# A runtime sortedness check on the edge list and a conditional counting sort ahead of the per-block edge walk

A Trainium2 kernel in raw Bass, reviewed for correctness before it was run.

## The reference

~~~python
import numpy as np
import jax
import jax.numpy as jnp
def _softmax(x, axis=-1):
    return jax.nn.softmax(x, axis=axis)
def _gelu(x):
    return jax.nn.gelu(x, approximate=True)
def _silu(x):
    return jax.nn.silu(x)
def _sigmoid(x):
    return jax.nn.sigmoid(x)
def _layernorm(x, axis=-1, eps=1e-05):
    m = jnp.mean(x, axis=axis, keepdims=True)
    v = jnp.var(x, axis=axis, keepdims=True)
    return (x - m) / jnp.sqrt(v + eps)
def _scatter_add(tgt, idx, src, axis=0):
    return tgt.at[idx].add(src)
def _segment_sum(src, seg, n):
    return jax.ops.segment_sum(src, seg, n)
kernel_name = 'mk_gnn_preln_d1_gnn_r8_7851a4'
def setup_inputs(seed: int=0):
    np.random.seed(seed)
    _w = jnp.asarray
    def _rec_inputs():
        import jax
        import jax.numpy as jnp
        _gk = jax.random.key(seed)
        x = -0.000202 + 1 * jax.random.normal(jax.random.fold_in(_gk, 1), (12500, 128), jnp.float32)
        src = jax.random.randint(jax.random.fold_in(_gk, 2), (200000,), 0, 12500, jnp.int32)
        dst = jnp.minimum((12500 * jax.random.uniform(jax.random.fold_in(_gk, 3), (200000,)) ** 2.0).astype(jnp.int32), 99999)
        _o = jnp.argsort(dst, stable=True)
        src = src[_o]
        dst = dst[_o]
        return (x, src, dst)
    x, src, dst = _rec_inputs()
    def _L0_gnn_setup():
        import jax, jax.numpy as jnp
        import numpy as np
        N, E = (6250, 100000)
        IN_C, HID, OUT_C = (128, 256, 128)
        EPS = 1e-05
        def _sage_conv(x, src, dst, Wl, bl, Wr):
            agg = jax.ops.segment_sum(x[src], dst, num_segments=x.shape[0])
            deg = jax.ops.segment_sum(jnp.ones_like(dst, dtype=x.dtype), dst, num_segments=x.shape[0])
            mean = agg / jnp.maximum(deg, 1.0)[:, None]
            return mean @ Wl + bl + x @ Wr
        def _batchnorm(x, g, b):
            m = jnp.mean(x, axis=0)
            v = jnp.mean((x - m) ** 2, axis=0)
            return (x - m) * jax.lax.rsqrt(v + EPS) * g + b
        key = jax.random.key(seed)
        ks = jax.random.split(key, 16)
        x = jax.random.normal(ks[0], (N, IN_C), dtype=jnp.float32)
        edge_index = jax.random.randint(ks[1], (2, E), 0, N, dtype=jnp.int64)
        def lin(k, fan_in, fan_out):
            bound = 1.0 / np.sqrt(fan_in)
            return jax.random.uniform(k, (fan_in, fan_out), jnp.float32, -bound, bound)
        return {'x': x, 'edge_index': edge_index, 'Wl0': lin(ks[2], IN_C, HID), 'bl0': jnp.zeros((HID,), jnp.float32), 'Wr0': lin(ks[3], IN_C, HID), 'g0': jnp.ones((HID,), jnp.float32), 'b0': jnp.zeros((HID,), jnp.float32), 'Wl1': lin(ks[4], HID, HID), 'bl1': jnp.zeros((HID,), jnp.float32), 'Wr1': lin(ks[5], HID, HID), 'g1': jnp.ones((HID,), jnp.float32), 'b1': jnp.zeros((HID,), jnp.float32), 'Wl2': lin(ks[6], HID, OUT_C), 'bl2': jnp.zeros((OUT_C,), jnp.float32), 'Wr2': lin(ks[7], HID, OUT_C)}
    _L0_gnn_all = _L0_gnn_setup()
    _L0_gnn_in = {k: v for k, v in _L0_gnn_all.items() if k in ('Wl0', 'bl0', 'Wr0', 'g0', 'b0', 'Wl1', 'bl1', 'Wr1', 'g1', 'b1', 'Wl2', 'bl2', 'Wr2')}
    del _L0_gnn_all
    return {'x': x, 'src': src, 'dst': dst, 'L0_gnn_Wl0': _L0_gnn_in['Wl0'], 'L0_gnn_bl0': _L0_gnn_in['bl0'], 'L0_gnn_Wr0': _L0_gnn_in['Wr0'], 'L0_gnn_g0': _L0_gnn_in['g0'], 'L0_gnn_b0': _L0_gnn_in['b0'], 'L0_gnn_Wl1': _L0_gnn_in['Wl1'], 'L0_gnn_bl1': _L0_gnn_in['bl1'], 'L0_gnn_Wr1': _L0_gnn_in['Wr1'], 'L0_gnn_g1': _L0_gnn_in['g1'], 'L0_gnn_b1': _L0_gnn_in['b1'], 'L0_gnn_Wl2': _L0_gnn_in['Wl2'], 'L0_gnn_bl2': _L0_gnn_in['bl2'], 'L0_gnn_Wr2': _L0_gnn_in['Wr2']}
def reference(x, src, dst, L0_gnn_Wl0, L0_gnn_bl0, L0_gnn_Wr0, L0_gnn_g0, L0_gnn_b0, L0_gnn_Wl1, L0_gnn_bl1, L0_gnn_Wr1, L0_gnn_g1, L0_gnn_b1, L0_gnn_Wl2, L0_gnn_bl2, L0_gnn_Wr2):
    import jax
    import jax.numpy as jnp
    def _L0_gnn_ref(x, edge_index, Wl0, bl0, Wr0, g0, b0, Wl1, bl1, Wr1, g1, b1, Wl2, bl2, Wr2):
        import jax, jax.numpy as jnp
        import numpy as np
        N, E = (6250, 100000)
        IN_C, HID, OUT_C = (128, 256, 128)
        EPS = 1e-05
        def _sage_conv(x, src, dst, Wl, bl, Wr):
            agg = jax.ops.segment_sum(x[src], dst, num_segments=x.shape[0])
            deg = jax.ops.segment_sum(jnp.ones_like(dst, dtype=x.dtype), dst, num_segments=x.shape[0])
            mean = agg / jnp.maximum(deg, 1.0)[:, None]
            return mean @ Wl + bl + x @ Wr
        def _batchnorm(x, g, b):
            m = jnp.mean(x, axis=0)
            v = jnp.mean((x - m) ** 2, axis=0)
            return (x - m) * jax.lax.rsqrt(v + EPS) * g + b
        src, dst = (edge_index[0], edge_index[1])
        h = _sage_conv(x, src, dst, Wl0, bl0, Wr0)
        h = jax.nn.relu(_batchnorm(h, g0, b0))
        h = _sage_conv(h, src, dst, Wl1, bl1, Wr1)
        h = jax.nn.relu(_batchnorm(h, g1, b1))
        return _sage_conv(h, src, dst, Wl2, bl2, Wr2)
    edge_index = jnp.stack([src, dst])
    h = jnp.maximum(_layernorm(x, axis=-1), 0.0)
    x = x + _L0_gnn_ref(h, edge_index, L0_gnn_Wl0, L0_gnn_bl0, L0_gnn_Wr0, L0_gnn_g0, L0_gnn_b0, L0_gnn_Wl1, L0_gnn_bl1, L0_gnn_Wr1, L0_gnn_g1, L0_gnn_b1, L0_gnn_Wl2, L0_gnn_bl2, L0_gnn_Wr2)
    return x
_drawn_inputs = setup_inputs
def setup_inputs(seed=0):
    import zlib
    import numpy as np
    out = dict(_drawn_inputs(seed))
    spreads = {'L0_gnn_bl0': (0.0, 0.1),
     'L0_gnn_g0': (1.0, 0.2),
     'L0_gnn_b0': (0.0, 0.1),
     'L0_gnn_bl1': (0.0, 0.1),
     'L0_gnn_g1': (1.0, 0.2),
     'L0_gnn_b1': (0.0, 0.1),
     'L0_gnn_bl2': (0.0, 0.1)}
    factors = {}
    for name, (base, spread) in spreads.items():
        noise = np.random.default_rng([zlib.crc32(name.encode()), seed]).standard_normal(out[name].shape)
        drawn = base * np.exp(spread * noise) if base else spread * noise
        out[name] = jnp.asarray(drawn.astype(out[name].dtype))
    for name, factor in factors.items():
        out[name] = (out[name] * factor).astype(out[name].dtype)
    return out
~~~

## The kernel before

This version passed the check below.

~~~python
import concourse.bass as bass
from concourse import mybir
from contextlib import ExitStack
P = 128
NODES = 12500
EDGES = 200000
IN_C, HID, OUT_C = 128, 256, 128
EPS = 1e-5
BLOCKS = -(-NODES // P)
PADDED = BLOCKS * P
LAST_ROWS = NODES - (BLOCKS - 1) * P
TILES = -(-EDGES // P)
WALK = TILES + BLOCKS - 1
KCH = -(-WALK // P)
STEPS = KCH * P
HALF = 8
PER_IT = 2 * HALF
ITERS = STEPS // PER_IT
TAB_ROWS = STEPS
PAD_EDGES = TAB_ROWS * P - EDGES
NO_NODE = 1 << 20
CH = 2 * P
CHUNKS = PADDED // CH
LAST_COLS = NODES - (CHUNKS - 1) * CH
def gnn_kernel(nc, x, src, dst, Wl0, bl0, Wr0, g0, b0, Wl1, bl1, Wr1, g1, b1, Wl2, bl2, Wr2, out):
    f32 = mybir.dt.float32
    i32 = mybir.dt.int32
    u32 = mybir.dt.uint32
    ALU = mybir.AluOpType
    ACT = mybir.ActivationFunctionType
    ds = bass.ds
    ctx = ExitStack()
    with ctx:
        def sb(name, shape, dt=f32):
            return ctx.enter_context(nc.sbuf_tensor(name, shape, dt))
        def sem(name):
            return ctx.enter_context(nc.semaphore(name))
        def dram(name, shape, dt=f32):
            return nc.dram_tensor(name, shape, dt, kind="Internal").ap()
        src_tab = dram("src_tab", [TAB_ROWS, P], i32)
        dst_tab = dram("dst_tab", [TAB_ROWS, P], i32)
        block_dram = dram("block_dram", [STEPS], i32)
        table = [dram("table0", [PADDED, IN_C]), dram("table1", [PADDED, HID]), dram("table2", [PADDED, OUT_C])]
        big = sb("big", [P, 3, PADDED])
        ring = sb("ring", [P, PER_IT, HID])
        onehot = sb("onehot", [P, PER_IT, P])
        idx_all = sb("idx_all", [P, STEPS], i32)
        rel_all = sb("rel_all", [P, STEPS])
        block_row = sb("block_row", [1, STEPS], i32)
        idx_now = sb("idx_now", [P, 2, HALF], i32)
        w0 = sb("w0", [P, 2, HID])
        w1 = sb("w1", [P, 2, 2, HID])
        w2 = sb("w2", [P, 2, 2 * OUT_C])
        cols = sb("cols", [P, 6, 2])
        bl2_all = sb("bl2_all", [P, OUT_C])
        iota_row = sb("iota_row", [P, P])
        part_col = sb("part_col", [P, 1])
        ident = sb("ident", [P, P])
        ones = sb("ones", [P, P])
        zeros = sb("zeros", [P, 1, CH])
        block_end = sb("block_end", [P, BLOCKS - 1])
        block_no = sb("block_no", [P, BLOCKS - 1])
        step_no = sb("step_no", [P, KCH])
        pads = sb("pads", [P, 2, P], i32)
        firsts = sb("firsts", [P, KCH], i32)
        firsts_f = sb("firsts_f", [P, KCH])
        ends = sb("ends", [P, BLOCKS - 1])
        block_of = sb("block_of", [P, KCH])
        first_node = sb("first_node", [P, KCH])
        first_node_i = sb("first_node_i", [P, KCH], i32)
        tile_no = sb("tile_no", [P, KCH], i32)
        stats = sb("stats", [P, 2 * CHUNKS, 6])
        rstd = sb("rstd", [P, BLOCKS])
        bn_mv = sb("bn_mv", [P, 2, 2])
        bn_scale = sb("bn_scale", [P, 2])
        bn_shift = sb("bn_shift", [P, 2])
        bn_tmp = sb("bn_tmp", [P, 2])
        row_stage = ring[:, 0:4, :].rearrange("p (u j) c -> p u j c", u=2)
        h_stage = ring[:, 8:12, :].rearrange("p (u j) c -> p u j c", u=2)
        src_nat = big[:, 2, 0:STEPS].bitcast(i32)
        dst_nat = big[:, 2, STEPS:2 * STEPS].bitcast(i32)
        src_f = big[:, 2, 2 * STEPS:3 * STEPS]
        rel_f = big[:, 2, 3 * STEPS:4 * STEPS]
        starts_below = big[:, 2, 4 * STEPS:4 * STEPS + KCH * (BLOCKS - 1)].rearrange("p (c b) -> p c b", c=KCH)
        below = big[:, 2, 6 * STEPS:6 * STEPS + KCH * (BLOCKS - 1)].rearrange("p (c b) -> p c b", c=KCH)
        res = big[:, 0, :].rearrange("p (b f) -> p b f", f=OUT_C)
        scratch = 6 * STEPS + KCH * (BLOCKS - 1)
        mv = big[:, 2, scratch:scratch + 2 * BLOCKS].rearrange("p (b s) -> p b s", s=2)
        nbias = big[:, 2, scratch + 2 * BLOCKS:scratch + 3 * BLOCKS]
        x_nat = big[:, 1, :].rearrange("p (b f) -> p b f", f=IN_C)
        ps = ctx.enter_context(nc.psum_tensor("ps", [P, 8, 512], f32))
        s_const = sem("s_const")
        s_pads = sem("s_pads")
        s_weights = sem("s_weights")
        s_x = sem("s_x")
        s_tabs = sem("s_tabs")
        s_firsts = sem("s_firsts")
        s_cmp = sem("s_cmp")
        s_counts = sem("s_counts")
        s_ids = sem("s_ids")
        s_brow_out = sem("s_brow_out")
        s_brow = sem("s_brow")
        s_nat = sem("s_nat")
        s_natf = sem("s_natf")
        s_edgeT = sem("s_edgeT")
        s_edges = sem("s_edges")
        s_dve = sem("s_dve")
        s_lnst = sem("s_lnst")
        s_var = sem("s_var")
        s_sd = sem("s_sd")
        s_lncoef = sem("s_lncoef")
        s_h0 = sem("s_h0")
        s_h0T = sem("s_h0T")
        s_h0ev = sem("s_h0ev")
        s_h0_out = [sem(f"s_h0_out{u}") for u in range(2)]
        s_tables = sem("s_tables")
        s_zero = sem("s_zero")
        s_idx = sem("s_idx")
        s_half = sem("s_half")
        s_rows = [sem(f"s_rows{h}") for h in range(2)]
        s_hot = sem("s_hot")
        s_sum = sem("s_sum")
        s_acc = sem("s_acc")
        s_mean = sem("s_mean")
        s_inv = sem("s_inv")
        s_zmm = sem("s_zmm")
        s_z = sem("s_z")
        s_bnst = sem("s_bnst")
        s_bnvar = sem("s_bnvar")
        s_bnsd = sem("s_bnsd")
        s_bn = sem("s_bn")
        s_h = sem("s_h")
        s_rowmm = sem("s_rowmm")
        s_selfmm = sem("s_selfmm")
        s_rowev = sem("s_rowev")
        s_selfev = sem("s_selfev")
        s_row_out = [sem(f"s_row_out{u}") for u in range(2)]
        s_h2 = sem("s_h2")
        s_pmm = sem("s_pmm")
        s_pev = sem("s_pev")
        s_p_out = [sem(f"s_p_out{u}") for u in range(2)]
        s_x2 = [sem(f"s_x2{u}") for u in range(2)]
        s_x2b = sem("s_x2b")
        s_r2 = sem("s_r2")
        s_out = sem("s_out")
        EVEN, ODD = (CHUNKS + 1) // 2, CHUNKS // 2
        def each_chunk(eng, body, peeled=1):
            for t in range(peeled):
                body(2 * t, 0, t)
                body(2 * t + 1, 1, t)
            with eng.Fori(peeled, CHUNKS // 2) as t:
                for u in range(2):
                    body(t * 2 + u, u, t)
            body(CHUNKS - 1, 0, CHUNKS // 2)
        def wait(eng, s, value):
            if not isinstance(value, int) or value > 0:
                eng.wait_ge(s, value)
        def last_chunk(n):
            return isinstance(n, int) and n == CHUNKS - 1
        block = ctx.enter_context(nc.Block())
        @block.sync
        def _(sp):
            flat = [tab.rearrange("t e -> (t e)") for tab in (src_tab, dst_tab)]
            for tab, edges in zip(flat, (src, dst)):
                sp.dma_start(tab[0:EDGES].rearrange("(a n) -> a n", a=16),
                             edges.rearrange("(a n) -> a n", a=16)).then_inc(s_tabs, 16)
            full = PAD_EDGES // P
            left = PAD_EDGES - full * P
            sp.wait_ge(s_pads, 3)
            for k, tab in enumerate(flat):
                sp.dma_start(tab[EDGES:EDGES + full * P].rearrange("(a n) -> a n", n=P),
                             pads[0:full, k, :]).then_inc(s_tabs, 16)
                sp.dma_start(tab[EDGES + full * P:EDGES + full * P + left].rearrange("(a n) -> a n", a=1),
                             pads[0:1, k, 0:left]).then_inc(s_tabs, 16)
            xb = x[0:(BLOCKS - 1) * P, :].rearrange("(b p) f -> p b f", p=P)
            sp.dma_start(x_nat[:, 0:BLOCKS - 1, :], xb).then_inc(s_x, 16)
            sp.dma_start(x_nat[0:LAST_ROWS, BLOCKS - 1, :], x[(BLOCKS - 1) * P:NODES, :]).then_inc(s_x, 16)
            sp.wait_ge(s_tabs, 16 * 6)
            with nc.allow_non_contiguous_dma(reason="one word of each tile"):
                sp.dma_start(firsts[:, :], dst_tab[:, 0].rearrange("(c p) -> p c", p=P)).then_inc(s_firsts, 16)
            sp.wait_ge(s_ids, 1)
            with nc.allow_non_contiguous_dma(reason="one word a step"):
                sp.dma_start(block_dram.rearrange("(c p) -> p c", p=P), first_node_i[:, :]).then_inc(s_brow_out, 16)
            sp.wait_ge(s_brow_out, 16)
            sp.dma_start(block_row[0:1, :], block_dram.rearrange("(a n) -> a n", a=1)).then_inc(s_brow, 16)
            tb0 = table[0].rearrange("(b p) f -> p b f", p=P)
            def store_h0(n, u, t):
                sp.wait_ge(s_h0, (n + 1) * 2)
                sp.dma_start(tb0[:, ds(n * 2, 2), :],
                             h_stage[:, u].rearrange("p j c -> p (j c)")[:, 0:CH].rearrange("p (j f) -> p j f", j=2)
                             ).then_inc(s_h0_out[u], 16)
            each_chunk(sp, store_h0)
            sp.wait_ge(s_h0_out[0], 16 * EVEN)
            sp.wait_ge(s_h0_out[1], 16 * ODD)
            sp.sem_inc(s_tables, 1)
            tb1 = table[1].rearrange("(b p) f -> p b f", p=P)
            def store_1(n, u, t):
                sp.wait_ge(s_rowev, n + 1)
                sp.dma_start(tb1[:, ds(n * 2, 2), :], row_stage[:, u]).then_inc(s_row_out[u], 16)
            each_chunk(sp, store_1)
            sp.wait_ge(s_row_out[0], 16 * EVEN)
            sp.wait_ge(s_row_out[1], 16 * ODD)
            sp.sem_inc(s_tables, 1)
            sp.wait_ge(s_sum, 2 + 2 * 2 * ITERS)
            tb2 = table[2].rearrange("(b p) f -> p b f", p=P)
            def load_x_store_2(n, u, t):
                wait(sp, s_r2, n - 1)
                if last_chunk(n):
                    sp.dma_start(row_stage[:, u, 1, 0:P], x[n * CH:n * CH + P, :]).then_inc(s_x2[u], 16)
                    sp.dma_start(row_stage[0:LAST_ROWS, u, 1, P:2 * P], x[n * CH + P:NODES, :]).then_inc(s_x2[u], 16)
                else:
                    sp.dma_start(row_stage[:, u, 1, :].rearrange("p (j f) -> p j f", j=2),
                                 x[ds(n * CH, CH), :].rearrange("(j p) f -> p j f", p=P)).then_inc(s_x2[u], 16)
                sp.wait_ge(s_pev, n + 1)
                sp.dma_start(tb2[:, ds(n * 2, 2), :],
                             row_stage[:, u, 0, :].rearrange("p (j f) -> p j f", j=2)).then_inc(s_p_out[u], 16)
            each_chunk(sp, load_x_store_2)
            sp.wait_ge(s_p_out[0], 16 * EVEN)
            sp.wait_ge(s_p_out[1], 16 * ODD)
            sp.sem_inc(s_tables, 1)
            sp.wait_ge(s_acc, PER_IT + 3 * PER_IT * ITERS)
            body_rows = (BLOCKS - 1) * P
            sp.dma_start(out[0:body_rows, :].rearrange("(b p) f -> p b f", p=P),
                         res[:, 0:BLOCKS - 1, :]).then_inc(s_out, 16)
            sp.dma_start(out[body_rows:NODES, :], res[0:LAST_ROWS, BLOCKS - 1, :]).then_inc(s_out, 16)
            sp.wait_ge(s_out, 32)
        @block.gpsimd
        def _(pool):
            pool.memset(pads[:, 0, :], 0).then_inc(s_pads, 1)
            pool.memset(pads[:, 1, :], NO_NODE).then_inc(s_pads, 1)
            pool.memset(x_nat[:, BLOCKS - 1, :], 0.0).then_inc(s_pads, 1)
            f = dict(allow_small_or_imprecise_dtypes=True)
            pool.iota(iota_row[:, :], [[1, P]], base=0, channel_multiplier=0, **f).then_inc(s_const, 1)
            pool.iota(part_col[:, :], [[0, 1]], base=0, channel_multiplier=1, **f).then_inc(s_const, 1)
            pool.iota(block_end[:, :], [[P, BLOCKS - 1]], base=P, channel_multiplier=0, **f).then_inc(s_const, 1)
            pool.iota(block_no[:, :], [[1, BLOCKS - 1]], base=0, channel_multiplier=0, **f).then_inc(s_const, 1)
            pool.iota(step_no[:, :], [[P, KCH]], base=0, channel_multiplier=1, **f).then_inc(s_const, 1)
            pool.memset(ones[:, :], 1.0).then_inc(s_const, 1)
            pool.memset(zeros[:, :, :], 0.0).then_inc(s_const, 1)
            pool.wait_ge(s_ids, 1)
            for c in range(KCH):
                for tab, nat in ((src_tab, src_nat), (dst_tab, dst_nat)):
                    pool.indirect_dma_start(
                        out=nat[:, c * P:(c + 1) * P], out_offset=None, in_=tab[:, :],
                        in_offset=bass.IndirectOffsetOnAxis(ap=tile_no[:, c:c + 1].bitcast(u32), axis=0),
                    ).then_inc(s_nat, 16)
            for layer in range(3):
                width = table[layer].shape[1]
                pool.wait_ge(s_tables, layer + 1)
                with pool.Fori(0, ITERS) as i:
                    for h in range(2):
                        pool.wait_ge(s_idx, i * 2 + (2 * ITERS * layer + h + 1))
                        pool.sem_inc(s_half, 1)
                        for j in range(HALF):
                            pool.indirect_dma_start(
                                out=ring[:, h * HALF + j, 0:width], out_offset=None, in_=table[layer][:, :],
                                in_offset=bass.IndirectOffsetOnAxis(ap=idx_now[:, h, j:j + 1].bitcast(u32), axis=0),
                            ).then_inc(s_rows[h], 16)
        @block.scalar
        def _(act):
            for k, w in enumerate((Wl0, Wr0)):
                act.dma_start(w0[:, k, :], w).then_inc(s_weights, 16)
            for k, w in enumerate((Wl1, Wr1)):
                act.dma_start(w1[:, k], w.rearrange("(k p) n -> p k n", p=P)).then_inc(s_weights, 16)
            for k, w in enumerate((Wl2, Wr2)):
                act.dma_start(w2[:, :, k * OUT_C:(k + 1) * OUT_C],
                              w.rearrange("(k p) n -> p k n", p=P)).then_inc(s_weights, 16)
            with nc.allow_non_contiguous_dma(reason="vectors over the features"):
                for k, v in enumerate((bl0, g0, b0, bl1, g1, b1)):
                    act.dma_start(cols[:, k, :], v.rearrange("(m p) -> p m", p=P)).then_inc(s_weights, 16)
            act.dma_start(bl2_all[:, :], bl2.rearrange("(a n) -> a n", a=1).to_broadcast([P, OUT_C])).then_inc(s_weights, 16)
            act.wait_ge(s_var, 1)
            nc.scalar.activation(rstd[:, :], rstd[:, :], ACT.Sqrt).then_inc(s_sd, 1)
            act.wait_ge(s_lncoef, 1)
            def normalise(n, u, t):
                wait(act, s_h0T, n - 1)
                wait(act, s_h0_out[u], t * 16)
                for j in range(2):
                    b = n * 2 + j
                    nc.scalar.activation(h_stage[:, u, 0, j * P:(j + 1) * P],
                                         x_nat[:, ds(b, 1), :].rearrange("p a f -> p (a f)"), ACT.Relu,
                                         bias=nbias[:, ds(b, 1)], scale=rstd[:, ds(b, 1)]).then_inc(s_h0, 1)
            each_chunk(act, normalise)
            act.wait_ge(s_h0, BLOCKS)
            nc.scalar.activation(big[:, 1, :].rearrange("p (n c) -> p n c", c=CH),
                                 zeros[:, :, :].to_broadcast([P, CHUNKS, CH]), ACT.Copy).then_inc(s_zero, 1)
            def stage_indices(layer):
                with act.Fori(0, ITERS) as i:
                    for h in range(2):
                        act.wait_ge(s_sum, i * 2 + (2 * ITERS * layer + h + 1))
                        nc.scalar.activation(idx_now[:, h, :], idx_all[:, ds(i * PER_IT + h * HALF, HALF)],
                                             ACT.Copy).then_inc(s_idx, 1)
            act.wait_ge(s_edges, 2)
            act.wait_ge(s_weights, 16 * 13)
            act.wait_ge(s_h0T, CHUNKS)
            stage_indices(0)
            def evacuate_z(n, u, t):
                act.wait_ge(s_zmm, n + 1)
                for m in range(2):
                    nc.scalar.activation(big[:, m, ds(n * CH, CH)], ps[:, u, m * CH:(m + 1) * CH], ACT.Identity,
                                         bias=cols[:, 0, m:m + 1]).then_inc(s_z, 1)
            each_chunk(act, evacuate_z)
            def batch_norm_sd(layer):
                act.wait_ge(s_bnvar, layer + 1)
                nc.scalar.activation(bn_tmp[:, :], bn_tmp[:, :], ACT.Sqrt).then_inc(s_bnsd, 1)
                act.wait_ge(s_bn, layer + 1)
            def relu_chunk(n, u, staged):
                for m in range(2):
                    nc.scalar.activation(h_stage[:, u, m, :], big[:, m, ds(n * CH, CH)], ACT.Relu,
                                         bias=bn_shift[:, m:m + 1], scale=bn_scale[:, m:m + 1]).then_inc(staged, 1)
            def relu_1(n, u, t):
                wait(act, s_selfmm, n - 1)
                relu_chunk(n, u, s_h)
            batch_norm_sd(0)
            each_chunk(act, relu_1)
            act.wait_ge(s_selfmm, CHUNKS)
            stage_indices(1)
            def relu_2(n, u, t):
                wait(act, s_pmm, n - 1)
                relu_chunk(n, u, s_h2)
            batch_norm_sd(1)
            each_chunk(act, relu_2)
            act.wait_ge(s_pmm, CHUNKS)
            act.wait_ge(s_r2, CHUNKS)
            stage_indices(2)
        @block.tensor
        def _(pe):
            pe.sem_inc(s_sum, 2)
            pe.wait_ge(s_const, 7)
            pe.wait_ge(s_cmp, KCH)
            for c in range(KCH):
                last = nc.tensor.matmul(ps[:, 0, 0:BLOCKS - 1], ones[:, :], starts_below[:, c, :],
                                        start=(c == 0), stop=(c == KCH - 1))
            last.then_inc(s_counts, 1)
            pe.wait_ge(s_natf, KCH + 1)
            for k, nat in enumerate((src_f, rel_f)):
                for c in range(KCH):
                    last = nc.tensor.transpose(ps[:, 4 * k + c // 4, (c % 4) * P:(c % 4 + 1) * P],
                                               nat[:, c * P:(c + 1) * P], ident[:, :])
                last.then_inc(s_edgeT, 1)
            def transpose_h0(n, u, t):
                pe.wait_ge(s_h0, (n + 1) * 2)
                wait(pe, s_h0ev, n - 1)
                for j in range(2):
                    last = nc.tensor.transpose(ps[:, u, j * P:(j + 1) * P], h_stage[:, u, 0, j * P:(j + 1) * P],
                                               ident[:, :])
                last.then_inc(s_h0T, 1)
            pe.wait_ge(s_edges, 2)
            each_chunk(pe, transpose_h0)
            pe.wait_ge(s_h0ev, CHUNKS)
            def sum_edges(layer):
                with pe.Fori(0, ITERS) as i:
                    for h in range(2):
                        pe.wait_ge(s_hot, i * 2 + (2 * ITERS * layer + h + 1))
                        pe.wait_ge(s_rows[h], i * (16 * HALF) + 16 * HALF * (ITERS * layer + 1))
                        pe.wait_ge(s_acc, i * PER_IT + (PER_IT * ITERS * layer + HALF * (h + 1)))
                        for j in range(HALF):
                            k = h * HALF + j
                            step = ps[:, k // 2, (k % 2) * 256:(k % 2) * 256 + 256]
                            if layer == 2:
                                last = nc.tensor.matmul(step[:, 0:P], onehot[:, k, :], ring[:, k, 0:OUT_C],
                                                        start=True, stop=True)
                                continue
                            second = ones[:, :] if layer == 0 else ring[:, k, P:2 * P]
                            nc.tensor.matmul(step[:, 0:P], ring[:, k, 0:P], onehot[:, k, :], start=True, stop=True)
                            last = nc.tensor.matmul(step[:, P:2 * P], second, onehot[:, k, :], start=True, stop=True)
                        last.then_inc(s_sum, 1)
            sum_edges(0)
            pe.wait_ge(s_weights, 16 * 13)
            pe.wait_ge(s_acc, PER_IT + PER_IT * ITERS)
            def z_chunk(n, u, t):
                pe.wait_ge(s_mean, n + 1)
                wait(pe, s_z, (n - 1) * 2)
                for m in range(2):
                    zm = ps[:, u, m * CH:(m + 1) * CH]
                    nc.tensor.matmul(zm, w0[:, 0, m * P:(m + 1) * P], big[:, 1, ds(n * CH, CH)], start=True, stop=False)
                    last = nc.tensor.matmul(zm, w0[:, 1, m * P:(m + 1) * P], big[:, 0, ds(n * CH, CH)],
                                            start=False, stop=True)
                last.then_inc(s_zmm, 1)
            each_chunk(pe, z_chunk)
            pe.wait_ge(s_z, 2 * CHUNKS)
            def rows_and_self(n, u, t):
                pe.wait_ge(s_h, (n + 1) * 2)
                wait(pe, s_rowev, n - 1)
                for j in range(2):
                    for k in range(2):
                        last = nc.tensor.matmul(ps[:, u, j * HID:(j + 1) * HID], h_stage[:, u, k, j * P:(j + 1) * P],
                                                w1[:, 0, k, :], start=(k == 0), stop=(k == 1))
                last.then_inc(s_rowmm, 1)
                wait(pe, s_selfev, (n - 1) * 2)
                for m in range(2):
                    for k in range(2):
                        last = nc.tensor.matmul(ps[:, 4 + u, m * CH:(m + 1) * CH], w1[:, 1, k, m * P:(m + 1) * P],
                                                h_stage[:, u, k, :], start=(k == 0), stop=(k == 1))
                last.then_inc(s_selfmm, 1)
            each_chunk(pe, rows_and_self)
            pe.wait_ge(s_rowev, CHUNKS)
            pe.wait_ge(s_selfev, 2 * CHUNKS)
            sum_edges(1)
            pe.wait_ge(s_acc, PER_IT + 2 * PER_IT * ITERS)
            def rows_2(n, u, t):
                pe.wait_ge(s_h2, (n + 1) * 2)
                wait(pe, s_r2, n - 1)
                for j in range(2):
                    for k in range(2):
                        last = nc.tensor.matmul(ps[:, u, j * 2 * OUT_C:(j + 1) * 2 * OUT_C],
                                                h_stage[:, u, k, j * P:(j + 1) * P], w2[:, k, :],
                                                start=(k == 0), stop=(k == 1))
                last.then_inc(s_pmm, 1)
            each_chunk(pe, rows_2)
            pe.wait_ge(s_r2, CHUNKS)
            sum_edges(2)
        @block.vector
        def _(dve):
            V = nc.vector
            done = [0]
            def link(ins):
                done[0] += 1
                ins.then_inc(s_dve, 1)
                dve.wait_ge(s_dve, done[0])
            dve.sem_inc(s_acc, PER_IT)
            dve.wait_ge(s_const, 7)
            link(V.tensor_scalar(ident[:, :], iota_row[:, :], part_col[:, 0:1], None, ALU.is_equal))
            dve.wait_ge(s_firsts, 16)
            link(V.tensor_copy(firsts_f[:, :], firsts[:, :]))
            for c in range(KCH):
                V.tensor_scalar(starts_below[:, c, :], block_end[:, :], firsts_f[:, c:c + 1], None,
                                ALU.is_gt).then_inc(s_cmp, 1)
            dve.wait_ge(s_counts, 1)
            link(V.tensor_scalar(ends[:, :], ps[:, 0, 0:BLOCKS - 1], 1.0, None, ALU.max))
            link(V.tensor_tensor(ends[:, :], ends[:, :], block_no[:, :], ALU.add))
            for c in range(KCH):
                left = V.tensor_scalar(below[:, c, :], ends[:, :], step_no[:, c:c + 1], 0.0, ALU.is_le, ALU.add,
                                       accum_out=block_of[:, c:c + 1])
                if c == KCH - 1:
                    link(left)
            link(V.tensor_scalar(first_node[:, :], block_of[:, :], float(P), None, ALU.mult))
            V.tensor_copy(first_node_i[:, :], first_node[:, :])
            link(V.tensor_tensor(tile_no[:, :], step_no[:, :], block_of[:, :], ALU.subtract))
            dve.sem_inc(s_ids, 1)
            dve.wait_ge(s_x, 32)
            with dve.Fori(0, CHUNKS) as n:
                for j in range(2):
                    V.bn_stats(stats[:, ds(n * 2 + j, 1), :].rearrange("p a s -> p (a s)"),
                               x_nat[:, ds(n * 2 + j, 1), :].rearrange("p a f -> p (a f)")).then_inc(s_lnst, 1)
            dve.wait_ge(s_lnst, BLOCKS)
            half_diff = mv[:, :, 1]
            link(V.tensor_tensor(mv[:, :, 0], stats[:, :, 1], stats[:, :, 4], ALU.add))
            link(V.tensor_scalar(mv[:, :, 0], mv[:, :, 0], 0.5, None, ALU.mult))
            link(V.tensor_tensor(half_diff, mv[:, :, 0], stats[:, :, 4], ALU.subtract))
            link(V.tensor_tensor(half_diff, half_diff, half_diff, ALU.mult))
            link(V.tensor_tensor(rstd[:, :], stats[:, :, 2], stats[:, :, 5], ALU.add))
            link(V.scalar_tensor_tensor(out=rstd[:, :], in0=rstd[:, :], scalar=1.0 / IN_C, in1=half_diff,
                                        op0=ALU.mult, op1=ALU.add))
            V.tensor_scalar(rstd[:, :], rstd[:, :], EPS, None, ALU.add).then_inc(s_var, 1)
            dve.wait_ge(s_sd, 1)
            link(V.reciprocal(rstd[:, :], rstd[:, :]))
            V.scalar_tensor_tensor(out=nbias[:, :], in0=mv[:, :, 0], scalar=-1.0, in1=rstd[:, :],
                                   op0=ALU.mult, op1=ALU.mult).then_inc(s_lncoef, 1)
            dve.wait_ge(s_nat, 16 * 2 * KCH)
            V.tensor_copy(src_f, src_nat).then_inc(s_natf, 1)
            for c in range(KCH):
                V.tensor_scalar(rel_f[:, c * P:(c + 1) * P], dst_nat[:, c * P:(c + 1) * P], first_node[:, c:c + 1],
                                None, ALU.subtract).then_inc(s_natf, 1)
            flat_ps = ps[:, :, :].rearrange("p a b -> p (a b)")
            for k, to in enumerate((idx_all, rel_all)):
                dve.wait_ge(s_edgeT, k + 1)
                V.tensor_copy(to[:, :], flat_ps[:, k * 2048:k * 2048 + STEPS]).then_inc(s_edges, 1)
            def keep_h0T(n, u, t):
                dve.wait_ge(s_h0T, n + 1)
                V.tensor_copy(big[:, 0, ds(n * CH, CH)], ps[:, u, 0:CH]).then_inc(s_h0ev, 1)
            each_chunk(dve, keep_h0T)
            dve.wait_ge(s_brow, 16)
            dve.wait_ge(s_edges, 2)
            V.memset(big[:, 2, :], 0.0).then_inc(s_zero, 1)
            dve.wait_ge(s_zero, 2)
            def hot(layer, i, h, j, node):
                if j == 0:
                    dve.wait_ge(s_sum, i * 2 + (2 * ITERS * layer + h + 1))
                k = h * HALF + j
                rel = rel_all[:, ds(i * PER_IT + k, 1)]
                if layer == 0:
                    ins = V.tensor_scalar(onehot[:, k, :], iota_row[:, :], rel, None, ALU.is_equal)
                else:
                    ins = V.scalar_tensor_tensor(out=onehot[:, k, :], in0=iota_row[:, :], scalar=rel,
                                                 in1=big[:, 2, ds(node, P)], op0=ALU.is_equal, op1=ALU.mult)
                if j == HALF - 1:
                    ins.then_inc(s_hot, 1)
            def accumulate(layer, i, h, j, node):
                if j == 0:
                    dve.wait_ge(s_sum, i * 2 + (2 * ITERS * layer + h + 3))
                k = h * HALF + j
                dve.wait_ge(s_acc, i * PER_IT + (PER_IT * ITERS * layer + PER_IT + k))
                step = ps[:, k // 2, (k % 2) * 256:(k % 2) * 256 + 256]
                if layer == 2:
                    sums = big[:, 0, ds(node, P)]
                    V.tensor_tensor(sums, sums, step[:, 0:P], ALU.add).then_inc(s_acc, 1)
                else:
                    first = 1 if layer == 0 else 0
                    sums = big[:, first:first + 2, ds(node, P)]
                    V.tensor_tensor(sums, sums, step.rearrange("p (m c) -> p m c", m=2), ALU.add).then_inc(s_acc, 1)
            def nodes_of(first, count):
                _, values = nc.values_load_multi_w_load_instructions(
                    block_row[0:1, ds(first, count)], engines=[mybir.EngineType.DVE],
                    min_val=0, max_val=PADDED - P,
                    skip_runtime_bounds_check_because="a step's block is a count of at most BLOCKS - 1 ends")
                return values
            def sum_edges(layer):
                nodes = nodes_of(0, PER_IT)
                for h in range(2):
                    for j in range(HALF):
                        hot(layer, 0, h, j, nodes[h * HALF + j])
                with dve.Fori(0, ITERS - 1) as i:
                    nodes = nodes_of(i * PER_IT, 2 * PER_IT)
                    for h in range(2):
                        for j in range(HALF):
                            accumulate(layer, i, h, j, nodes[h * HALF + j])
                            hot(layer, i + 1, h, j, nodes[PER_IT + h * HALF + j])
                nodes = nodes_of(STEPS - PER_IT, PER_IT)
                for h in range(2):
                    for j in range(HALF):
                        accumulate(layer, ITERS - 1, h, j, nodes[h * HALF + j])
                dve.wait_ge(s_acc, PER_IT + PER_IT * ITERS * (layer + 1))
            sum_edges(0)
            link(V.tensor_scalar(big[:, 2, :], big[:, 2, :], 1.0, None, ALU.max))
            def mean(n, u, t):
                inv = big[:, 2, ds(n * CH, CH)]
                V.reciprocal(inv, inv).then_inc(s_inv, 1)
                dve.wait_ge(s_inv, n + 1)
                V.tensor_tensor(big[:, 1, ds(n * CH, CH)], big[:, 1, ds(n * CH, CH)], big[:, 2, ds(n * CH, CH)],
                                ALU.mult).then_inc(s_mean, 1)
            each_chunk(dve, mean)
            def chunk_stats(n):
                c = LAST_COLS if last_chunk(n) else CH
                for m in range(2):
                    V.bn_stats(stats[:, ds(n + m * CHUNKS, 1), :].rearrange("p a s -> p (a s)"),
                               big[:, m, ds(n * CH, c)]).then_inc(s_bnst, 1)
            def stats_z(n, u, t):
                dve.wait_ge(s_z, (n + 1) * 2)
                chunk_stats(n)
            each_chunk(dve, stats_z)
            def batch_norm(layer):
                dve.wait_ge(s_bnst, 2 * CHUNKS * (layer + 1))
                for m in range(2):
                    link(V.bn_aggr(bn_mv[:, m, :],
                                   stats[:, m * CHUNKS:(m + 1) * CHUNKS, :].rearrange("p a s -> p (a s)")))
                V.tensor_scalar(bn_tmp[:, :], bn_mv[:, :, 1], EPS, None, ALU.add).then_inc(s_bnvar, 1)
                dve.wait_ge(s_bnsd, layer + 1)
                link(V.reciprocal(bn_tmp[:, :], bn_tmp[:, :]))
                link(V.tensor_tensor(bn_scale[:, :], bn_tmp[:, :], cols[:, 3 * layer + 1, :], ALU.mult))
                link(V.tensor_tensor(bn_tmp[:, :], bn_mv[:, :, 0], bn_scale[:, :], ALU.mult))
                V.tensor_tensor(bn_shift[:, :], cols[:, 3 * layer + 2, :], bn_tmp[:, :], ALU.subtract).then_inc(s_bn, 1)
            dve.wait_ge(s_weights, 16 * 13)
            batch_norm(0)
            def keep_rows_1(n, u, t):
                dve.wait_ge(s_rowmm, n + 1)
                wait(dve, s_row_out[u], t * 16)
                V.tensor_copy(row_stage[:, u].rearrange("p j c -> p (j c)"), ps[:, u, :]).then_inc(s_rowev, 1)
                dve.wait_ge(s_selfmm, n + 1)
                for m in range(2):
                    V.tensor_scalar(big[:, m, ds(n * CH, CH)], ps[:, 4 + u, m * CH:(m + 1) * CH], cols[:, 3, m:m + 1],
                                    None, ALU.add).then_inc(s_selfev, 1)
            each_chunk(dve, keep_rows_1)
            dve.wait_ge(s_selfev, 2 * CHUNKS)
            sum_edges(1)
            with dve.Fori(0, CHUNKS - 1) as n:
                chunk_stats(n)
            chunk_stats(CHUNKS - 1)
            batch_norm(1)
            def keep_rows_2(n, u, t):
                dve.wait_ge(s_x2[u], 16 * t + (32 if last_chunk(n) else 16))
                xs = row_stage[:, u, 1, :].rearrange("p (j f) -> p j f", j=2)
                V.tensor_tensor(xs, xs, bl2_all[:, :].rearrange("p (a f) -> p a f", a=1).to_broadcast([P, 2, OUT_C]),
                                ALU.add).then_inc(s_x2b, 1)
                dve.wait_ge(s_pmm, n + 1)
                wait(dve, s_p_out[u], t * 16)
                both = ps[:, u, :].rearrange("p (j c) -> p j c", j=2)
                V.tensor_copy(row_stage[:, u, 0, :].rearrange("p (j f) -> p j f", j=2),
                              both[:, :, 0:OUT_C]).then_inc(s_pev, 1)
                dve.wait_ge(s_x2b, n + 1)
                V.tensor_tensor(res[:, ds(n * 2, 2), :], both[:, :, OUT_C:2 * OUT_C], xs, ALU.add).then_inc(s_r2, 1)
            each_chunk(dve, keep_rows_2)
            dve.wait_ge(s_r2, CHUNKS)
            sum_edges(2)
_INS = ["x", "src", "dst", "L0_gnn_Wl0", "L0_gnn_bl0", "L0_gnn_Wr0", "L0_gnn_g0", "L0_gnn_b0", "L0_gnn_Wl1",
        "L0_gnn_bl1", "L0_gnn_Wr1", "L0_gnn_g1", "L0_gnn_b1", "L0_gnn_Wl2", "L0_gnn_bl2", "L0_gnn_Wr2"]
def kernel(**inputs):
    import numpy as _np
    import concourse.bacc as _bacc
    from concourse import mybir as _mybir
    from concourse.bass_utils import run_bass_kernel_spmd as _run
    nc = _bacc.Bacc("TRN2", target_bir_lowering=False, num_devices=1)
    arrays, args = {}, []
    for name in _INS:
        a = _np.ascontiguousarray(inputs[name])
        arrays[f"in_{name}"] = a
        args.append(nc.dram_tensor(f"in_{name}", a.shape, _mybir.dt.from_np(a.dtype), kind="ExternalInput").ap())
    args.append(nc.dram_tensor("out_0", (NODES, OUT_C), _mybir.dt.float32, kind="ExternalOutput").ap())
    gnn_kernel(nc, *args)
    r = _run(nc, [arrays], core_ids=[0])
    return r.results[0]["out_0"]
~~~

## The change

The kernel used to rely on edges arriving ordered by destination. This version compares every destination with its successor, sums the falls over all partitions, and puts the total where four engines can load it. When the total is above zero, the engines run a stable counting sort by 128-node block: one pass tallies buckets, and a second computes each edge's place and scatters source and destination back into `src_tab` and `dst_tab`. Edges that already come sorted skip this work and go straight to the existing walk.

~~~diff
--- before.py
+++ after.py
@@ -17,8 +17,9 @@
 PER_IT = 2 * HALF
 ITERS = STEPS // PER_IT
 TAB_ROWS = STEPS
 PAD_EDGES = TAB_ROWS * P - EDGES
+BUCKETS = BLOCKS + 1
 NO_NODE = 1 << 20
 CH = 2 * P
 CHUNKS = PADDED // CH
 LAST_COLS = NODES - (CHUNKS - 1) * CH
@@ -37,9 +38,9 @@
             return ctx.enter_context(nc.semaphore(name))
         def dram(name, shape, dt=f32):
             return nc.dram_tensor(name, shape, dt, kind="Internal").ap()
         src_tab = dram("src_tab", [TAB_ROWS, P], i32)
-        dst_tab = dram("dst_tab", [TAB_ROWS, P], i32)
+        dst_tab = dram("dst_tab", [TAB_ROWS + 1, P], i32)
         block_dram = dram("block_dram", [STEPS], i32)
         table = [dram("table0", [PADDED, IN_C]), dram("table1", [PADDED, HID]), dram("table2", [PADDED, OUT_C])]
         big = sb("big", [P, 3, PADDED])
         ring = sb("ring", [P, PER_IT, HID])
@@ -74,8 +75,9 @@
         bn_mv = sb("bn_mv", [P, 2, 2])
         bn_scale = sb("bn_scale", [P, 2])
         bn_shift = sb("bn_shift", [P, 2])
         bn_tmp = sb("bn_tmp", [P, 2])
+        unsorted = sb("unsorted", [P, 1], i32)
         row_stage = ring[:, 0:4, :].rearrange("p (u j) c -> p u j c", u=2)
         h_stage = ring[:, 8:12, :].rearrange("p (u j) c -> p u j c", u=2)
         src_nat = big[:, 2, 0:STEPS].bitcast(i32)
         dst_nat = big[:, 2, STEPS:2 * STEPS].bitcast(i32)
@@ -83,8 +85,19 @@
         rel_f = big[:, 2, 3 * STEPS:4 * STEPS]
         starts_below = big[:, 2, 4 * STEPS:4 * STEPS + KCH * (BLOCKS - 1)].rearrange("p (c b) -> p c b", c=KCH)
         below = big[:, 2, 6 * STEPS:6 * STEPS + KCH * (BLOCKS - 1)].rearrange("p (c b) -> p c b", c=KCH)
         res = big[:, 0, :].rearrange("p (b f) -> p b f", f=OUT_C)
+        dst_here, dst_next = (big[:, 0, k * STEPS:(k + 1) * STEPS].bitcast(i32) for k in range(2))
+        falls = big[:, 0, 2 * STEPS:3 * STEPS]
+        src_by_edge, dst_by_edge = (big[:, 0, k * STEPS:(k + 1) * STEPS].bitcast(i32) for k in range(2, 4))
+        bucket_i = big[:, 0, 4 * STEPS:5 * STEPS].bitcast(i32)
+        bucket = big[:, 0, 5 * STEPS:6 * STEPS]
+        sort_area = big[:, 0, 6 * STEPS:6 * STEPS + 8 * P].rearrange("p (k n) -> p k n", n=P)
+        in_bucket, counts, base, before, earlier, bucket_no = (sort_area[:, k, 0:BUCKETS] for k in range(6))
+        is_before = sort_area[:, 6, :]
+        fall_sum, place = sort_area[:, 7, 0:1], sort_area[:, 7, 1:2]
+        place_i = sort_area[:, 7, 2:3].bitcast(i32)
+        moved = sort_area[:, 7, 3:5].bitcast(i32)
         scratch = 6 * STEPS + KCH * (BLOCKS - 1)
         mv = big[:, 2, scratch:scratch + 2 * BLOCKS].rearrange("p (b s) -> p b s", s=2)
         nbias = big[:, 2, scratch + 2 * BLOCKS:scratch + 3 * BLOCKS]
         x_nat = big[:, 1, :].rearrange("p (b f) -> p b f", f=IN_C)
@@ -93,8 +106,20 @@
         s_pads = sem("s_pads")
         s_weights = sem("s_weights")
         s_x = sem("s_x")
         s_tabs = sem("s_tabs")
+        s_check = sem("s_check")
+        s_falls = sem("s_falls")
+        s_fallsum = sem("s_fallsum")
+        s_unsorted = sem("s_unsorted")
+        s_by_edge = sem("s_by_edge")
+        s_onehot = sem("s_onehot")
+        s_tally = sem("s_tally")
+        s_tallied = sem("s_tallied")
+        s_place = sem("s_place")
+        s_begin = sem("s_begin")
+        s_moved = sem("s_moved")
+        s_order = sem("s_order")
         s_firsts = sem("s_firsts")
         s_cmp = sem("s_cmp")
         s_counts = sem("s_counts")
         s_ids = sem("s_ids")
@@ -156,8 +181,11 @@
             if not isinstance(value, int) or value > 0:
                 eng.wait_ge(s, value)
         def last_chunk(n):
             return isinstance(n, int) and n == CHUNKS - 1
+        def if_unsorted(eng):
+            eng.wait_ge(s_unsorted, 1)
+            return eng.If(nc.values_load(unsorted[0:1, 0:1], engines=[eng.engine], min_val=0, max_val=STEPS * P) > 0)
         block = ctx.enter_context(nc.Block())
         @block.sync
         def _(sp):
             flat = [tab.rearrange("t e -> (t e)") for tab in (src_tab, dst_tab)]
@@ -171,14 +199,23 @@
                 sp.dma_start(tab[EDGES:EDGES + full * P].rearrange("(a n) -> a n", n=P),
                              pads[0:full, k, :]).then_inc(s_tabs, 16)
                 sp.dma_start(tab[EDGES + full * P:EDGES + full * P + left].rearrange("(a n) -> a n", a=1),
                              pads[0:1, k, 0:left]).then_inc(s_tabs, 16)
+            sp.dma_start(dst_tab[TAB_ROWS:TAB_ROWS + 1, :], pads[0:1, 1, :]).then_inc(s_tabs, 16)
             xb = x[0:(BLOCKS - 1) * P, :].rearrange("(b p) f -> p b f", p=P)
             sp.dma_start(x_nat[:, 0:BLOCKS - 1, :], xb).then_inc(s_x, 16)
             sp.dma_start(x_nat[0:LAST_ROWS, BLOCKS - 1, :], x[(BLOCKS - 1) * P:NODES, :]).then_inc(s_x, 16)
-            sp.wait_ge(s_tabs, 16 * 6)
+            sp.wait_ge(s_tabs, 16 * 7)
+            for to, first in ((dst_here, 0), (dst_next, 1)):
+                sp.dma_start(to.rearrange("p (c e) -> p c e", e=P),
+                             flat[1][first:first + STEPS * P].rearrange("(c p e) -> p c e", p=P, e=P)).then_inc(s_check, 16)
+            with if_unsorted(sp):
+                with nc.allow_non_contiguous_dma(reason="only for edges that come unsorted"):
+                    for tab, to in ((src_tab, src_by_edge), (dst_tab, dst_by_edge)):
+                        sp.dma_start(to, tab[0:TAB_ROWS, :].rearrange("t e -> e t")).then_inc(s_by_edge, 16)
+            sp.wait_ge(s_order, 1)
             with nc.allow_non_contiguous_dma(reason="one word of each tile"):
-                sp.dma_start(firsts[:, :], dst_tab[:, 0].rearrange("(c p) -> p c", p=P)).then_inc(s_firsts, 16)
+                sp.dma_start(firsts[:, :], dst_tab[0:TAB_ROWS, 0].rearrange("(c p) -> p c", p=P)).then_inc(s_firsts, 16)
             sp.wait_ge(s_ids, 1)
             with nc.allow_non_contiguous_dma(reason="one word a step"):
                 sp.dma_start(block_dram.rearrange("(c p) -> p c", p=P), first_node_i[:, :]).then_inc(s_brow_out, 16)
             sp.wait_ge(s_brow_out, 16)
@@ -236,8 +273,19 @@
             pool.iota(block_no[:, :], [[1, BLOCKS - 1]], base=0, channel_multiplier=0, **f).then_inc(s_const, 1)
             pool.iota(step_no[:, :], [[P, KCH]], base=0, channel_multiplier=1, **f).then_inc(s_const, 1)
             pool.memset(ones[:, :], 1.0).then_inc(s_const, 1)
             pool.memset(zeros[:, :, :], 0.0).then_inc(s_const, 1)
+            with if_unsorted(pool):
+                with pool.Fori(0, TAB_ROWS) as t:
+                    pool.wait_ge(s_place, t + 1)
+                    pool.sem_inc(s_begin, 1)
+                    for k, tab in enumerate((src_tab, dst_tab)):
+                        pool.indirect_dma_start(
+                            out=tab[0:TAB_ROWS, :].rearrange("t (e a) -> (t e) a", a=1),
+                            out_offset=bass.IndirectOffsetOnAxis(ap=place_i.bitcast(u32), axis=0),
+                            in_=moved[:, k:k + 1], in_offset=None).then_inc(s_moved, 16)
+                    pool.wait_ge(s_moved, t * 32 + 32)
+            pool.sem_inc(s_order, 1)
             pool.wait_ge(s_ids, 1)
             for c in range(KCH):
                 for tab, nat in ((src_tab, src_nat), (dst_tab, dst_nat)):
                     pool.indirect_dma_start(
@@ -326,8 +374,18 @@
         @block.tensor
         def _(pe):
             pe.sem_inc(s_sum, 2)
             pe.wait_ge(s_const, 7)
+            pe.wait_ge(s_falls, 1)
+            nc.tensor.matmul(ps[:, 0, 0:1], ones[:, :], fall_sum, start=True, stop=True).then_inc(s_fallsum, 1)
+            with if_unsorted(pe):
+                with pe.Fori(0, TAB_ROWS) as t:
+                    pe.wait_ge(s_onehot, t + 1)
+                    nc.tensor.matmul(ps[:, 0, 0:BUCKETS], ones[:, :], in_bucket, start=True, stop=True).then_inc(s_tally, 1)
+                with pe.Fori(TAB_ROWS, 2 * TAB_ROWS) as t:
+                    pe.wait_ge(s_onehot, t + 1)
+                    nc.tensor.matmul(ps[:, 0, 0:BUCKETS], ones[:, :], in_bucket, start=True, stop=True)
+                    nc.tensor.matmul(ps[:, 1, 0:BUCKETS], is_before, in_bucket, start=True, stop=True).then_inc(s_tally, 1)
             pe.wait_ge(s_cmp, KCH)
             for c in range(KCH):
                 last = nc.tensor.matmul(ps[:, 0, 0:BLOCKS - 1], ones[:, :], starts_below[:, c, :],
                                         start=(c == 0), stop=(c == KCH - 1))
@@ -420,8 +478,44 @@
                 dve.wait_ge(s_dve, done[0])
             dve.sem_inc(s_acc, PER_IT)
             dve.wait_ge(s_const, 7)
             link(V.tensor_scalar(ident[:, :], iota_row[:, :], part_col[:, 0:1], None, ALU.is_equal))
+            dve.wait_ge(s_check, 32)
+            link(V.tensor_tensor(falls, dst_next, dst_here, ALU.is_lt))
+            V.reduce_sum(fall_sum, falls, mybir.AxisListType.X).then_inc(s_falls, 1)
+            dve.wait_ge(s_fallsum, 1)
+            V.tensor_copy(unsorted[:, :], ps[:, 0, 0:1]).then_inc(s_unsorted, 1)
+            with if_unsorted(dve):
+                dve.wait_ge(s_by_edge, 32)
+                V.tensor_scalar(is_before, iota_row[:, :], part_col[:, 0:1], None, ALU.is_gt)
+                V.tensor_copy(bucket_no, iota_row[:, 0:BUCKETS])
+                V.memset(counts, 0.0)
+                link(V.tensor_scalar(bucket_i, dst_by_edge, P.bit_length() - 1, None, ALU.arith_shift_right))
+                link(V.tensor_scalar(bucket, bucket_i, float(BUCKETS - 1), None, ALU.min))
+                with dve.Fori(0, TAB_ROWS) as t:
+                    V.tensor_scalar(in_bucket, bucket_no, bucket[:, ds(t, 1)], None, ALU.is_equal).then_inc(s_onehot, 1)
+                    dve.wait_ge(s_tally, t + 1)
+                    V.tensor_tensor(counts, counts, ps[:, 0, 0:BUCKETS], ALU.add).then_inc(s_tallied, 1)
+                    dve.wait_ge(s_tallied, t + 1)
+                link(V.tensor_tensor_scan(base, ones[:, 0:BUCKETS], counts, 0.0, ALU.mult, ALU.add))
+                link(V.tensor_tensor(base, base, counts, ALU.subtract))
+                with dve.Fori(TAB_ROWS, 2 * TAB_ROWS) as t:
+                    V.tensor_scalar(in_bucket, bucket_no, bucket[:, ds(t - TAB_ROWS, 1)], None,
+                                    ALU.is_equal).then_inc(s_onehot, 1)
+                    dve.wait_ge(s_tally, t + 1)
+                    V.tensor_tensor(before, base, ps[:, 1, 0:BUCKETS], ALU.add).then_inc(s_tallied, 1)
+                    dve.wait_ge(s_tallied, t * 4 - (4 * TAB_ROWS - TAB_ROWS - 1))
+                    V.tensor_tensor(base, base, ps[:, 0, 0:BUCKETS], ALU.add)
+                    V.tensor_tensor(earlier, before, in_bucket, ALU.mult).then_inc(s_tallied, 1)
+                    dve.wait_ge(s_tallied, t * 4 - (4 * TAB_ROWS - TAB_ROWS - 2))
+                    V.reduce_sum(place, earlier, mybir.AxisListType.X).then_inc(s_tallied, 1)
+                    V.tensor_copy(moved[:, 0:1], src_by_edge[:, ds(t - TAB_ROWS, 1)])
+                    V.tensor_copy(moved[:, 1:2], dst_by_edge[:, ds(t - TAB_ROWS, 1)])
+                    dve.wait_ge(s_tallied, t * 4 - (4 * TAB_ROWS - TAB_ROWS - 3))
+                    V.tensor_copy(place_i, place).then_inc(s_tallied, 1)
+                    dve.wait_ge(s_tallied, t * 4 - (4 * TAB_ROWS - TAB_ROWS - 4))
+                    dve.sem_inc(s_place, 1)
+                    dve.wait_ge(s_moved, t * 32 - (TAB_ROWS * 32 - 32))
             dve.wait_ge(s_firsts, 16)
             link(V.tensor_copy(firsts_f[:, :], firsts[:, :]))
             for c in range(KCH):
                 V.tensor_scalar(starts_below[:, c, :], block_end[:, :], firsts_f[:, c:c + 1], None,
~~~

## The check

The check is the build for the chip, then a run in the instruction-level simulator with its race detector on. The run must end, and the outputs must be finite and agree with the reference within bounds. The ways it can end:

A. it passes
B. a data race: two accesses to the same memory (SBUF, PSUM or DRAM) that nothing orders, a PSUM bank conflict among them
C. a semaphore race: a wait that different increments can meet, or an increment or clear that is not ordered with a wait and can change what the wait sees
D. deadlock or hang: instructions wait on each other for ever, whether the build finds the cycle, the simulator stops, or the run times out
E. NaN or inf turns up in an output or on the way
F. wrong values: finite, but they differ from the reference by more than the check allows
G. a read of memory that was never written or still holds another tile's data, or an access out of bounds
H. the build refuses the kernel: no space, an operand or instruction that the hardware rules do not allow, or a check of the builder such as low-precision accumulation
I. the chip stops the program with an error

## The review, before the run

**Which way the branch goes.** The reference sorts `dst` with a stable argsort, and every value is below 12500. The tail is 12992 pads of `NO_NODE`, plus the new row 1664, also `NO_NODE`. `is_lt` on `dst_next, dst_here` is therefore 0 everywhere, and values up to 2^20 compare exactly in fp32. `fall_sum` is 0, the ones-matmul gives 0 and `unsorted` is 0. The checked run skips all four `if_unsorted` bodies, so every count must balance with the bodies skipped.

**Counts across the skipped body (least trust).** DVE's `link` keeps a build-time counter: `done[0] += 1`, `ins.then_inc(s_dve, 1)`, `dve.wait_ge(s_dve, done[0])`.
- Before the branch it is called for `ident` (1) and `falls` (2).
- Inside `with if_unsorted(dve):` it is called four times: `bucket_i`, `bucket`, the scan into `base`, and the subtract. Tracing the body raises `done[0]` to 6 whether or not the body runs.
- The first call after the branch is `link(V.tensor_copy(firsts_f[:, :], firsts[:, :]))`. It emits a wait for `s_dve >= 7`.

At run time the skipped body gives no increments, so `s_dve` holds 2 and becomes 3 when that copy completes. Nothing but `link` on DVE increments `s_dve`, so the missing four never arrive and DVE stops there for good.

The other engines follow. PE waits at `pe.wait_ge(s_cmp, KCH)`, because the 13 `starts_below` compares come after the stuck wait. SP and Pool wait on `s_ids`. ACT waits on `s_var`. There is no else branch or `sem_inc` to make up the difference.

**Other semaphores on the skipped path.**
- `s_tabs`: seven DMAs against `16 * 7`; closed.
- `s_check`: two DMAs against 32; closed.
- `s_falls`, `s_fallsum` and `s_unsorted`: one increment each, in a chain DVE → PE → DVE → all four readers. No cycle.
- `s_order`: Pool increments it outside its If, so SP's `firsts` load is released either way.
- `s_by_edge`, `s_onehot`, `s_tally`, `s_tallied`, `s_place` and `s_moved` are waited on only inside the bodies; safe when skipped.

**Memory.** The new scratch ends at 6·1664 + 8·128 = 11008 of 12544 columns of `big[:, 0]`. That plane has no earlier user, and its next writer is `keep_h0T`, much later on DVE. `falls` is linked before `reduce_sum`. PE's read of `fall_sum` is ordered by `s_falls` and `s_fallsum`. `dst_by_edge` overlays nothing still live in `dst_here`.

**PSUM.** PE writes `ps[:, 0, 0:1]`, and DVE's copy raises `s_unsorted`. PE waits on that inside `if_unsorted` before it writes bank 0 again for the counts. No bank conflict.

**Shapes and bounds.** `dst_next` reads flat elements 1 to 212992 of a table with 1665·128 = 213120, which is in bounds and fully written. `firsts` now slices `0:TAB_ROWS`, which keeps 13·128 rows. Tile indices stay below 1664.

**Sort body, if it ran.** The `s_tallied` offsets give 1665, 1666, 1667 and 1668 on the first second-pass trip, matching 1664 tallies plus four increments per trip. `s_moved` peaks at 53248; the existing `s_rows` already reaches 39936. `moved` and `place_i` are rewritten only after `s_moved`. The four `link` increments would also occur here, so the mismatch belongs to the sorted case alone.

**Build.** The element-wise transposed loads give 8·1664 = 13312 descriptors per DMA engine, plus one for the semaphore, under the 65,535 limit that the Trainium skill's "DMA: Bandwidth & Descriptors" states. Loading a register for `If` on SP, Pool, PE and DVE is new here, which leaves a small chance of refusal.

A 2%, B 1%, C 2%, D 90%, E 0.5%, F 1%, G 0.5%, H 2.5%, I 0.5%

Forecast: D.

## The result

The version deadlocked.

~~~text
DeadlockException: Deadlock detected!
simulate(): machine quiescent with 57 timeline(s) still parked — deadlock:
  core 0 I-1548: parked on SemWait { wait: SyncWait { sync_type: semaphore, id: 127, ant_name: Some("s_dve"), wait_mode: sem_ge_imm, wait_value: Some(7), wait_reg: None }, receive_overhead_ns: 7 }
  core 0 I-1549: parked on DeviceAcquire { device: Engine { engine: DVE, component: WAIT_STAGE }, role: OTHER, parts: DeviceParts { mask: 65535, mode: 0 } }
  core 0 I-1550: parked on DeviceAcquire { device: Engine { engine: DVE, component: WAIT_STAGE }, role: OTHER, parts: DeviceParts { mask: 65535, mode: 0 } }
  core 0 I-1551: parked on DeviceAcquire { device: Engine { engine: DVE, component: WAIT_STAGE }, role: OTHER, parts: DeviceParts { mask: 65535, mode: 0 } }
  core 0 I-1552: parked on DeviceAcquire { device: Engine { engine: DVE, component: WAIT_STAGE }, role: OTHER, parts: DeviceParts { mask: 65535, mode: 0 } }
  core 0 I-1553: parked on DeviceAcquire { device: Engine { engine: DVE, component: WAIT_STAGE }, role: OTHER, parts: DeviceParts { mask: 65535, mode: 0 } }
  core 0 I-1554: parked on DeviceAcquire { device: Engine { engine: DVE, component: WAIT_STAGE }, role: OTHER, parts: DeviceParts { mask: 65535, mode: 0 } }
  core 0 I-1555: parked on DeviceAcquire { device: Engine { engine: DVE, component: WAIT_STAGE }, role: OTHER, parts: DeviceParts { mask: 65535, mode: 0 } }
  core 0 I-1556: parked on DeviceAcquire { device: Engine { engine: DVE, component: WAIT_STAGE }, role: OTHER, parts: DeviceParts { mask: 65535, mode: 0 } }
  core 0 I-1560: parked on DeviceAcquire { device: Engine { engine: DVE, component: ISSUE_QUEUE }, role: OTHER, parts: DeviceParts { mask: 65535, mode: 0 } }
  core 0 I-284: parked on SemWait { wait: SyncWait { sync_type: semaphore, id: 120, ant_name: Some("s_ids"), wait_mode: sem_ge_imm, wait_value: Some(1), wait_reg: None }, receive_overhead_ns: 8 }
  core 0 I-575: parked on SemWait { wait: SyncWait { sync_type: semaphore, id: 129, ant_name: Some("s_var"), wait_mode: sem_ge_imm, wait_value: Some(1), wait_reg: None }, receive_overhead_ns: 8 }
  core 0 I-577: parked on DeviceAcquire { device: Engine { engine: Activation, component: WAIT_STAGE }, role: OTHER, parts: DeviceParts { mask: 65535, mode: 0 } }
  core 0 I-578: parked on DeviceAcquire { device: Engine { engine: Activation, component: WAIT_STAGE }, role: OTHER, parts: DeviceParts { mask: 65535, mode: 0 } }
  core 0 I-579: parked on DeviceAcquire { device: Engine { engine: Activation, componen
~~~

## The repair

A later version passed the same check. Against the failing version:

~~~diff
--- before.py
+++ after.py
@@ -130,6 +130,7 @@
         s_edgeT = sem("s_edgeT")
         s_edges = sem("s_edges")
         s_dve = sem("s_dve")
+        s_sort = sem("s_sort")
         s_lnst = sem("s_lnst")
         s_var = sem("s_var")
         s_sd = sem("s_sd")
@@ -471,11 +472,11 @@
         @block.vector
         def _(dve):
             V = nc.vector
-            done = [0]
-            def link(ins):
-                done[0] += 1
-                ins.then_inc(s_dve, 1)
-                dve.wait_ge(s_dve, done[0])
+            done = {s_dve: 0, s_sort: 0}
+            def link(ins, s=s_dve):
+                done[s] += 1
+                ins.then_inc(s, 1)
+                dve.wait_ge(s, done[s])
             dve.sem_inc(s_acc, PER_IT)
             dve.wait_ge(s_const, 7)
             link(V.tensor_scalar(ident[:, :], iota_row[:, :], part_col[:, 0:1], None, ALU.is_equal))
@@ -489,15 +490,15 @@
                 V.tensor_scalar(is_before, iota_row[:, :], part_col[:, 0:1], None, ALU.is_gt)
                 V.tensor_copy(bucket_no, iota_row[:, 0:BUCKETS])
                 V.memset(counts, 0.0)
-                link(V.tensor_scalar(bucket_i, dst_by_edge, P.bit_length() - 1, None, ALU.arith_shift_right))
-                link(V.tensor_scalar(bucket, bucket_i, float(BUCKETS - 1), None, ALU.min))
+                link(V.tensor_scalar(bucket_i, dst_by_edge, P.bit_length() - 1, None, ALU.arith_shift_right), s_sort)
+                link(V.tensor_scalar(bucket, bucket_i, float(BUCKETS - 1), None, ALU.min), s_sort)
                 with dve.Fori(0, TAB_ROWS) as t:
                     V.tensor_scalar(in_bucket, bucket_no, bucket[:, ds(t, 1)], None, ALU.is_equal).then_inc(s_onehot, 1)
                     dve.wait_ge(s_tally, t + 1)
                     V.tensor_tensor(counts, counts, ps[:, 0, 0:BUCKETS], ALU.add).then_inc(s_tallied, 1)
                     dve.wait_ge(s_tallied, t + 1)
-                link(V.tensor_tensor_scan(base, ones[:, 0:BUCKETS], counts, 0.0, ALU.mult, ALU.add))
-                link(V.tensor_tensor(base, base, counts, ALU.subtract))
+                link(V.tensor_tensor_scan(base, ones[:, 0:BUCKETS], counts, 0.0, ALU.mult, ALU.add), s_sort)
+                link(V.tensor_tensor(base, base, counts, ALU.subtract), s_sort)
                 with dve.Fori(TAB_ROWS, 2 * TAB_ROWS) as t:
                     V.tensor_scalar(in_bucket, bucket_no, bucket[:, ds(t - TAB_ROWS, 1)], None,
                                     ALU.is_equal).then_inc(s_onehot, 1)
~~~

## Which parts matter

Each of these was run through the same check:

- only the part of the repair at lines 133 to 133 (from `s_lnst = sem("s_lnst")`) of the failing version: deadlocked, as before
- the repair without its part at lines 492 to 493 (from `link(V.tensor_scalar(bucket_i, dst_by_edge, P.bit_length() - 1, None, `) of the failing version: deadlocked, as before
- the repair without its part at lines 499 to 500 (from `link(V.tensor_tensor_scan(base, ones[:, 0:BUCKETS], counts, 0.0, ALU.m`) of the failing version: deadlocked, as before

## Why

**The fault.** `link` pairs an increment with a wait whose value is fixed when the code is traced: `done[0] += 1`, `ins.then_inc(s_dve, 1)`, `dve.wait_ge(s_dve, done[0])`. The change puts four such calls inside `with if_unsorted(dve):`. Tracing enters the body once and advances the counter. The machine enters it only if `unsorted` is above zero.

**The arithmetic, in DVE's code order.**
- `ident` takes value 1 and `falls` takes value 2. Both run.
- In the body, `bucket_i`, `bucket`, the `tensor_tensor_scan` and the subtract take 3, 4, 5 and 6.
- After the body, `link(V.tensor_copy(firsts_f[:, :], firsts[:, :]))` takes 7.

The reference sorts the edges by `dst` and the tail holds `NO_NODE`, so `falls` is zero everywhere and the body is skipped. Two increments have happened, and the copy to `firsts_f` makes the third. The wait asks for 7, and only `link` raises `s_dve`. This is the tool's first parked line: I-1548 on `s_dve` with `wait_value: Some(7)`.

**Waiter and holder.** The four increments stand earlier in DVE's own stream, in the skipped body. The wait stands after them. So DVE waits for increments it has already passed by; this is a shortfall in a count, and no two engines need to wait on each other to start it.

The other parked lines follow from it:
- `s_ids` is raised by `dve.sem_inc(s_ids, 1)`, further down the DVE stream. SP and Pool wait for it, and one such wait is I-284.
- `s_var` is raised later still on DVE. ACT waits for it at I-575.
- PE's wait on `s_cmp` needs the 13 `starts_below` compares behind the stuck wait. The printed message is cut off and does not show this one.

**The repair.** `done` becomes a count per semaphore, `link` takes the semaphore as an argument, and the four calls in the body use the new `s_sort`. With the body skipped, neither the increments nor the waits on `s_sort` execute, and `firsts_f` asks for `s_dve >= 3`, which is reached. With the body taken, `s_sort` counts 1 to 4 inside it and `s_dve` still reaches 3. The counts agree on both paths, so this cures the fault and does not merely quiet the check.

**What the partial runs decide.** Declaring `s_sort` alone still deadlocked. Leaving out the `bucket_i` and `bucket` edits still deadlocked, and so did leaving out the scan and subtract edits. In either of the last two cases two conditional links stay on `s_dve`, so `firsts_f` would ask for 5 with 3 available. Those runs' messages are not shown. Both pairs of edits are therefore needed. The declaration and the new `link` are what those edits call on; no run keeps the four edits and omits either of them. The sorting arithmetic, the PSUM use, the DMAs and the other semaphores are the same in the passing version.

**Not settled.** The message prints neither the value of `s_dve` nor which way the branch went; both come from the code and the inputs. The unsorted path was not run, before or after the repair. By count, the failing version would balance there.

## On a chip

It would hang on a chip as well whenever the edges come sorted, because the wait for 7 can never be met and nothing else raises `s_dve`. This rests on the counts in the code and on the Trainium skill's "Debugging Trainium Hangs", which lists unsatisfiable semaphore waits among the causes of kernel hangs; no run on a chip is shown.

## The review in hindsight

The review was right in letter and cause. The deciding step was to settle first that the check's inputs skip the body, and then to recount every semaphore on that path. This led to "Tracing the body raises `done[0]` to 6 whether or not the body runs" and to a wait for `s_dve >= 7`, the value the tool printed, with only 3 increments available in all.

Its list of followers also fits: the message shows waits on `s_ids` and `s_var`, and the PE wait on `s_cmp` is not in the part printed. By the counts it was right to confine the mismatch to sorted edges, though the unsorted side was not run.

One memory check is thinner than the rest. It mentions `dst_by_edge`, but `src_by_edge` shares the columns of `falls` (both start at `2 * STEPS`). That reuse is safe: SP issues the load only after `s_unsorted`, which follows the `reduce_sum` of `falls` through `s_falls` and `s_fallsum`. The omission does not touch the result.

## What to carry to other kernels

When code moves under a runtime branch, look for Python counters that turn into semaphore wait values, because tracing advances them even if the machine skips the body. Recount each semaphore used after the branch once with the body taken and once with it skipped; where the later waits have values fixed at tracing, the totals must match. In this kernel a semaphore of its own, raised and awaited only inside the body, made the count of `s_dve` equal on both paths, and both pairs of conditional `link` calls had to move to it: with either pair left behind, the kernel still deadlocked.
